# Head-stage parameter loads and weight folding rescheduled between queues, with the waits of the degree-root step rewritten

A Trainium2 kernel in raw Bass, reviewed for correctness before it was run.

## The reference

~~~python
import numpy as np
import jax
import jax.numpy as jnp
def _softmax(x, axis=-1):
    return jax.nn.softmax(x, axis=axis)
def _gelu(x):
    return jax.nn.gelu(x, approximate=True)
def _silu(x):
    return jax.nn.silu(x)
def _sigmoid(x):
    return jax.nn.sigmoid(x)
def _layernorm(x, axis=-1, eps=1e-05):
    m = jnp.mean(x, axis=axis, keepdims=True)
    v = jnp.var(x, axis=axis, keepdims=True)
    return (x - m) / jnp.sqrt(v + eps)
def _scatter_add(tgt, idx, src, axis=0):
    return tgt.at[idx].add(src)
def _segment_sum(src, seg, n):
    return jax.ops.segment_sum(src, seg, n)
kernel_name = 'mk_gnn_resnorm_d4_gnn_r16_d107ea'
def setup_inputs(seed: int=0):
    np.random.seed(seed)
    _w = jnp.asarray
    def _rec_inputs():
        import jax
        import jax.numpy as jnp
        _gk = jax.random.key(seed)
        x = -0.000202 + 1 * jax.random.normal(jax.random.fold_in(_gk, 1), (6250, 64), jnp.float32)
        src = jax.random.randint(jax.random.fold_in(_gk, 2), (200000,), 0, 6250, jnp.int32)
        dst = jax.random.randint(jax.random.fold_in(_gk, 3), (200000,), 0, 6250, jnp.int32)
        _o = jnp.argsort(dst, stable=True)
        src = src[_o]
        dst = dst[_o]
        edge_attr_16 = 0.000254156 + 0.999948 * jax.random.normal(jax.random.fold_in(_gk, 11), (200000, 16), jnp.float32)
        edge_weight = jax.random.uniform(jax.random.fold_in(_gk, 13), (200000,), jnp.float32, 0.0, 0.999999)
        edge_weight_n2 = jax.random.uniform(jax.random.fold_in(_gk, 14), (200000,), jnp.float32, 0.0, 0.999999)
        return (x, src, dst, edge_attr_16, edge_weight, edge_weight_n2)
    x, src, dst, edge_attr_16, edge_weight, edge_weight_n2 = _rec_inputs()
    def _L0_gnn_setup():
        import jax, jax.numpy as jnp
        import numpy as np
        N = 6250
        E = 100000
        F_IN = 64
        HID = 128
        OUT = 64
        def _sage(x, src, dst, Wn, bn, Wr):
            msg = x[src]
            agg = jax.ops.segment_sum(msg, dst, num_segments=N)
            deg = jax.ops.segment_sum(jnp.ones((src.shape[0],), x.dtype), dst, num_segments=N)
            mean = agg / jnp.maximum(deg, 1.0)[:, None]
            return mean @ Wn + bn + x @ Wr
        key = jax.random.key(seed)
        ks = jax.random.split(key, 12)
        s = lambda k, i, o: jax.random.normal(k, (i, o), jnp.float32) / np.sqrt(i)
        x = jax.random.normal(ks[0], (N, F_IN), jnp.float32)
        edge_index = jax.random.randint(ks[1], (2, E), 0, N, dtype=jnp.int64)
        return {'x': x, 'edge_index': edge_index, 'W1n': s(ks[2], F_IN, HID), 'b1n': jnp.zeros((HID,), jnp.float32), 'W1r': s(ks[3], F_IN, HID), 'Wl1': s(ks[4], F_IN, HID), 'bl1': jnp.zeros((HID,), jnp.float32), 'W2n': s(ks[5], HID, OUT), 'b2n': jnp.zeros((OUT,), jnp.float32), 'W2r': s(ks[6], HID, OUT), 'Wl2': s(ks[7], HID, OUT), 'bl2': jnp.zeros((OUT,), jnp.float32)}
    _L0_gnn_all = _L0_gnn_setup()
    _L0_gnn_in = {k: v for k, v in _L0_gnn_all.items() if k in ('W1n', 'b1n', 'W1r', 'Wl1', 'bl1', 'W2n', 'b2n', 'W2r', 'Wl2', 'bl2')}
    del _L0_gnn_all
    def _L1_gnn_setup():
        import jax, jax.numpy as jnp
        import numpy as np
        N_NODES = 6250
        N_EDGES = 100000
        D_FEAT = 64
        key = jax.random.key(seed)
        k1, k2 = jax.random.split(key)
        x = jax.random.normal(k1, (N_NODES, D_FEAT), dtype=jnp.float32)
        edge_index = jax.random.randint(k2, (2, N_EDGES), 0, N_NODES, dtype=jnp.int64)
        return {'x': x, 'edge_index': edge_index}
    _L1_gnn_all = _L1_gnn_setup()
    _L1_gnn_in = {k: v for k, v in _L1_gnn_all.items() if k in ()}
    del _L1_gnn_all
    def _L2_gnn_setup():
        import jax, jax.numpy as jnp
        import numpy as np
        N, E, D_IN, D_OUT = (4096, 65536, 64, 64)
        EPS = 1e-08
        key = jax.random.key(seed)
        ks = jax.random.split(key, 8)
        h = jax.random.normal(ks[0], (N, D_IN), dtype=jnp.float32)
        edge_index = jax.random.randint(ks[1], (2, E), 0, N, dtype=jnp.int64 if jax.config.jax_enable_x64 else jnp.int32)
        adj_v = jax.random.uniform(ks[2], (E,), dtype=jnp.float32)
        deg_v = jax.random.uniform(ks[3], (E,), dtype=jnp.float32)
        W = jax.random.normal(ks[4], (D_IN, D_OUT), dtype=jnp.float32) / np.sqrt(D_IN)
        b = jax.random.normal(ks[5], (D_OUT,), dtype=jnp.float32) * 0.01
        deg_coeff = jnp.array([0.5, 0.0], dtype=jnp.float32)
        coeff_param = jnp.zeros((3,), dtype=jnp.float32)
        scale_param = 2.0 * jnp.ones((1,), dtype=jnp.float32)
        return {'h': h, 'edge_index': edge_index, 'adj_v': adj_v, 'deg_v': deg_v, 'W': W, 'b': b, 'deg_coeff': deg_coeff, 'coeff_param': coeff_param, 'scale_param': scale_param}
    _L2_gnn_all = _L2_gnn_setup()
    _L2_gnn_in = {k: v for k, v in _L2_gnn_all.items() if k in ('W', 'b', 'deg_coeff', 'coeff_param', 'scale_param')}
    del _L2_gnn_all
    def _L3_gnn_setup():
        import jax, jax.numpy as jnp
        import numpy as np
        N, E, C, CE = (3125, 50000, 64, 16)
        NEG_SLOPE = 0.2
        key = jax.random.key(seed)
        k1, k2, k3, k4, k5 = jax.random.split(key, 5)
        x = jax.random.normal(k1, (N, C), dtype=jnp.float32)
        edge_index = jax.random.randint(k2, (2, E), 0, N, dtype=jnp.int64)
        edge_attr = jax.random.normal(k3, (E, CE), dtype=jnp.float32)
        bw = float(np.sqrt(6.0 / C))
        W = jax.random.uniform(k4, (C, C), minval=-bw, maxval=bw, dtype=jnp.float32)
        ba = float(np.sqrt(6.0 / (2 * C + CE)))
        w_att = jax.random.uniform(k5, (1, 2 * C + CE), minval=-ba, maxval=ba, dtype=jnp.float32)
        bias = jnp.zeros((C,), dtype=jnp.float32)
        return {'x': x, 'edge_index': edge_index, 'edge_attr': edge_attr, 'W': W, 'w_att': w_att, 'bias': bias}
    _L3_gnn_all = _L3_gnn_setup()
    _L3_gnn_in = {k: v for k, v in _L3_gnn_all.items() if k in ('W', 'w_att', 'bias')}
    del _L3_gnn_all
    return {'x': x, 'src': src, 'dst': dst, 'edge_attr_16': edge_attr_16, 'edge_weight': edge_weight, 'edge_weight_n2': edge_weight_n2, 'L0_gnn_W1n': _L0_gnn_in['W1n'], 'L0_gnn_b1n': _L0_gnn_in['b1n'], 'L0_gnn_W1r': _L0_gnn_in['W1r'], 'L0_gnn_Wl1': _L0_gnn_in['Wl1'], 'L0_gnn_bl1': _L0_gnn_in['bl1'], 'L0_gnn_W2n': _L0_gnn_in['W2n'], 'L0_gnn_b2n': _L0_gnn_in['b2n'], 'L0_gnn_W2r': _L0_gnn_in['W2r'], 'L0_gnn_Wl2': _L0_gnn_in['Wl2'], 'L0_gnn_bl2': _L0_gnn_in['bl2'], 'L2_gnn_W': _L2_gnn_in['W'], 'L2_gnn_b': _L2_gnn_in['b'], 'L2_gnn_deg_coeff': _L2_gnn_in['deg_coeff'], 'L2_gnn_coeff_param': _L2_gnn_in['coeff_param'], 'L2_gnn_scale_param': _L2_gnn_in['scale_param'], 'L3_gnn_W': _L3_gnn_in['W'], 'L3_gnn_w_att': _L3_gnn_in['w_att'], 'L3_gnn_bias': _L3_gnn_in['bias']}
def reference(x, src, dst, edge_attr_16, edge_weight, edge_weight_n2, L0_gnn_W1n, L0_gnn_b1n, L0_gnn_W1r, L0_gnn_Wl1, L0_gnn_bl1, L0_gnn_W2n, L0_gnn_b2n, L0_gnn_W2r, L0_gnn_Wl2, L0_gnn_bl2, L2_gnn_W, L2_gnn_b, L2_gnn_deg_coeff, L2_gnn_coeff_param, L2_gnn_scale_param, L3_gnn_W, L3_gnn_w_att, L3_gnn_bias):
    import jax
    import jax.numpy as jnp
    def _L0_gnn_ref(x, edge_index, W1n, b1n, W1r, Wl1, bl1, W2n, b2n, W2r, Wl2, bl2):
        import jax, jax.numpy as jnp
        import numpy as np
        N = 6250
        E = 100000
        F_IN = 64
        HID = 128
        OUT = 64
        def _sage(x, src, dst, Wn, bn, Wr):
            msg = x[src]
            agg = jax.ops.segment_sum(msg, dst, num_segments=N)
            deg = jax.ops.segment_sum(jnp.ones((src.shape[0],), x.dtype), dst, num_segments=N)
            mean = agg / jnp.maximum(deg, 1.0)[:, None]
            return mean @ Wn + bn + x @ Wr
        src, dst = (edge_index[0], edge_index[1])
        h = _sage(x, src, dst, W1n, b1n, W1r) + (x @ Wl1 + bl1)
        h = jax.nn.relu(h)
        out = _sage(h, src, dst, W2n, b2n, W2r) + (h @ Wl2 + bl2)
        return out
    def _L1_gnn_ref(x, edge_index):
        import jax, jax.numpy as jnp
        import numpy as np
        N_NODES = 6250
        N_EDGES = 100000
        D_FEAT = 64
        src, dst = (edge_index[0], edge_index[1])
        n = x.shape[0]
        deg = jax.ops.segment_sum(jnp.ones_like(dst, dtype=x.dtype), dst, num_segments=n)
        deg_inv_sqrt = jnp.where(deg > 0, jax.lax.rsqrt(jnp.maximum(deg, 1.0)), 0.0)
        norm = deg_inv_sqrt[src] * deg_inv_sqrt[dst]
        msgs = x[src] * norm[:, None]
        out = jax.ops.segment_sum(msgs, dst, num_segments=n)
        return out
    def _L2_gnn_ref(h, edge_index, adj_v, deg_v, W, b, deg_coeff, coeff_param, scale_param):
        import jax, jax.numpy as jnp
        import numpy as np
        N, E, D_IN, D_OUT = (4096, 65536, 64, 64)
        EPS = 1e-08
        n_nodes = h.shape[0]
        Wh = h @ W + b
        row, col = (edge_index[0], edge_index[1])
        sc = jax.nn.softplus(deg_coeff[0] * deg_v + deg_coeff[1])
        Wr = Wh[row]
        Wc = Wh[col]
        dot = jnp.sum(Wr * Wc, axis=-1)
        nr = jnp.sqrt(jnp.sum(Wr * Wr, axis=-1))
        nc = jnp.sqrt(jnp.sum(Wc * Wc, axis=-1))
        sim = dot / jnp.maximum(nr * nc, EPS)
        sim_pos = jax.nn.relu(sim)
        sim_neg = -jax.nn.relu(-sim)
        no_diag = (row != col).astype(Wh.dtype)
        base = adj_v * sc * no_diag
        prop_pos = jax.ops.segment_sum((base * sim_pos)[:, None] * Wc, row, num_segments=n_nodes)
        prop_neg = jax.ops.segment_sum((base * sim_neg)[:, None] * Wc, row, num_segments=n_nodes)
        coeff = jax.nn.softmax(coeff_param)
        scale = jax.nn.softplus(scale_param)
        return scale * (coeff[0] * prop_pos + coeff[1] * prop_neg + coeff[2] * Wh)
    def _L3_gnn_ref(x, edge_index, edge_attr, W, w_att, bias):
        import jax, jax.numpy as jnp
        import numpy as np
        N, E, C, CE = (3125, 50000, 64, 16)
        NEG_SLOPE = 0.2
        n = x.shape[0]
        c = x.shape[1]
        ce = edge_attr.shape[1]
        h = x @ W
        src, dst = (edge_index[0], edge_index[1])
        x_i = h[dst]
        x_j = h[src]
        wa = w_att[0]
        alpha = x_i @ wa[:c] + edge_attr @ wa[c:c + ce] + x_j @ wa[c + ce:]
        alpha = jnp.where(alpha > 0, alpha, NEG_SLOPE * alpha)
        m = jax.ops.segment_max(alpha, dst, num_segments=n)
        m = jnp.where(jnp.isfinite(m), m, 0.0)
        a = jnp.exp(alpha - m[dst])
        s = jax.ops.segment_sum(a, dst, num_segments=n)
        a = a / (s[dst] + 1e-16)
        out = jax.ops.segment_sum(a[:, None] * x_j, dst, num_segments=n) + bias
        return out
    edge_index = jnp.stack([src, dst])
    x = _layernorm(x + _L0_gnn_ref(x, edge_index, L0_gnn_W1n, L0_gnn_b1n, L0_gnn_W1r, L0_gnn_Wl1, L0_gnn_bl1, L0_gnn_W2n, L0_gnn_b2n, L0_gnn_W2r, L0_gnn_Wl2, L0_gnn_bl2), axis=-1)
    x = _layernorm(x + _L1_gnn_ref(x, edge_index), axis=-1)
    x = _layernorm(x + _L2_gnn_ref(x, edge_index, edge_weight, edge_weight_n2, L2_gnn_W, L2_gnn_b, L2_gnn_deg_coeff, L2_gnn_coeff_param, L2_gnn_scale_param), axis=-1)
    x = _layernorm(x + _L3_gnn_ref(x, edge_index, edge_attr_16, L3_gnn_W, L3_gnn_w_att, L3_gnn_bias), axis=-1)
    return x
_drawn_inputs = setup_inputs
def setup_inputs(seed=0):
    import zlib
    import numpy as np
    out = dict(_drawn_inputs(seed))
    spreads = {'L0_gnn_b1n': (0.0, 0.1),
     'L0_gnn_bl1': (0.0, 0.1),
     'L0_gnn_b2n': (0.0, 0.1),
     'L0_gnn_bl2': (0.0, 0.1),
     'L2_gnn_coeff_param': (0.0, 0.8),
     'L3_gnn_bias': (0.0, 0.1)}
    factors = {'edge_attr_16': 3.026,
     'edge_weight_n2': 6.414,
     'L2_gnn_b': 4.115,
     'L2_gnn_deg_coeff': 3.222,
     'L3_gnn_w_att': 3.242}
    for name, (base, spread) in spreads.items():
        noise = np.random.default_rng([zlib.crc32(name.encode()), seed]).standard_normal(out[name].shape)
        drawn = base * np.exp(spread * noise) if base else spread * noise
        out[name] = jnp.asarray(drawn.astype(out[name].dtype))
    for name, factor in factors.items():
        out[name] = (out[name] * factor).astype(out[name].dtype)
    return out
~~~

## The kernel before

This version passed the check below.

Parts that the change does not touch are left out, as marked.

~~~python
from contextlib import ExitStack
import numpy as np
import concourse.bass as bass
from concourse import mybir
F32 = mybir.dt.float32
I32 = mybir.dt.int32
BF16 = mybir.dt.bfloat16
ALU = mybir.AluOpType
ACT = mybir.ActivationFunctionType
AX = mybir.AxisListType.X
P = 128
N = 6250
E = 200000
D = 64
NB = 49
NP = P * NB
LASTN = N - (NB - 1) * P
C = 1568
LASTE = E - (P - 1) * C
EP = P * C
ZROW = EP
K = 48
W = 66
TR = NP + P
NC = NB * NB
NK = EP // 32
KB = C // 32
NF = 10
CH = 36
CP = CH // 2
BIG = 1e30
BLOCKS = [(k, min(K, C - k)) for k in range(0, C, K)]
NBK = len(BLOCKS)
ADDR = bass.IndirectOffsetOnAxis
FORCE = 0.0
# ... lines 36 to 42 left out
def gnn_kernel(nc, x, src, dst, eattr, ew, ew2, W1n, b1n, W1r, Wl1, bl1, W2n, b2n, W2r, Wl2, bl2,
               W2g, b2g, dcoef, cpar, spar, W3, watt, bias3, out):
    with ExitStack() as ctx:
        def sb(name, shape, dt=F32):
            return ctx.enter_context(nc.sbuf_tensor(name, shape, dt))
        def sem(name):
            return Sem(ctx.enter_context(nc.semaphore(name)))
        def dram(name, shape, dt=F32):
            return nc.dram_tensor(name, shape, dt, kind="Internal").ap()
        S64 = dram("S64", (EP + 1, D))
        S66 = dram("S66", (EP + 1, W))
        AXD = dram("AXD", (EP + NP, 1))
# ... lines 55 to 58 left out
        ACC = dram("ACC", (TR, D))
        AD = dram("AD", (NB, P, NB * P), BF16)
        ROWS = dram("ROWS", (NC, 2, P), BF16)
        ROWS3 = dram("ROWS3", (2, NB, NB * P), BF16)
        OND = dram("OND", (NB, P, NB * P), BF16)
        OSD = dram("OSD", (NB, P, NB * P), BF16)
        REC = dram("REC", (NK + 4 * CH, NF * 32), BF16)
        BE = dram("BE", (2, EP))
        ENDS = dram("ENDS", (2, EP), I32)
        MSK = dram("MSK", (NB, NB, 2, P), BF16)
        U = sb("U", [P, 20800])
        EDG = sb("EDG", [P, 6 * C])
# ... lines 71 to 73 left out
        X = sb("X", [P, NB, D])
        A = sb("A", [P, NB, W])
        T = sb("T", [P, NB, W])
        MISC = sb("MISC", [P, 13 * P])
        trilo, triup, triin, onesf, Wst, W2c, wtmp, small, small2 = (MISC[:, P * n:P * n + P] for n in range(9))
        catT, hT = (MISC[:, P * n:P * n + 2 * P].rearrange("p (a f) -> p a f", a=2) for n in (9, 11))
        ident = sb("ident", [P, P])
# ... lines 81 to 87 left out
        negp = sb("negp", [P, 1])
        bias1 = sb("bias1", [P, 2])
        bias1s = sb("bias1s", [P, 1])
        brow = sb("brow", [P, 3, D])
        Wg = sb("Wg", [D, D])
        W3s = sb("W3s", [D, D])
        war = sb("war", [P, 144])
        sc = sb("sc", [P, 48])
# ... lines 96 to 101 left out
        ps = [ctx.enter_context(nc.psum_tensor(f"ps{i}", [P, 512], F32)) for i in range(8)]
        Aflat = A[:, :, :].rearrange("p a b -> p (a b)")
        Tflat = T[:, :, :].rearrange("p a b -> p (a b)")
        E3v = E3[:, :, :, :].rearrange("p i f j -> p i j f")
        cat = [small, small2]
        def bc(ap, shape):
            return ap.to_broadcast(shape)
# ... lines 109 to 120 left out
        RB = part(4 * C, KB * NF * 16).bitcast(BF16).rearrange("p (k f) -> p k f", f=NF)
        RW = part(4 * C, KB * NF * 16).bitcast(I32).rearrange("p (k w) -> p k w", w=NF // 2)
# ... lines 123 to 131 left out
        KE, NEB = 98, 8
        EBLOCKS = [(k, min(KE, C - k)) for k in range(0, C, KE)]
        NEA = len(EBLOCKS)
        RUNS = [(0, 14), (14, 28), (28, 42), (42, KB)]
        RUNB = [-(-32 * b1 // KE) for _, b1 in RUNS]
# ... lines 137 to 139 left out
        POOLED = (4, 5, 6, 8, 9, 10, 12, 13, 15)
        wrow = ps[6][:, 0:16]
        iota1 = edge[:, 0:2, :].rearrange("p a b -> p (a b)")[:, 0:64].bitcast(BF16)
        pad_src, pad_dst = sem("pad_src"), sem("pad_dst")
        ld_edges, ld_w, ld_x, ld_par = sem("ld_edges"), sem("ld_w"), sem("ld_x"), sem("ld_par")
        consts, filled, const_b = sem("consts"), sem("filled"), sem("const_b")
        arg_in, arg_out = sem("arg_in"), sem("arg_out")
        ints, field_a, att_a, att_d = sem("ints"), sem("field_act"), sem("attribute_act"), sem("attribute_dve")
        split_in = sem("split_in")
        cnt_in, cnt_mm, idx_ok = sem("cnt_in"), sem("cnt_mm"), sem("idx_ok")
        rec_st, side_st = sem("rec_stored"), sem("side_stored")
        ea_used = sem("ea_used")
        ea_ld = [sem(f"ea_ld{i}") for i in range(NEB)]
        war_ld, weighted, packed = sem("war_ld"), sem("attribute_weighted"), sem("fields_packed")
        def rows_of(d):
            return d[0:(P - 1) * C].rearrange("(p k) -> p k", k=C), d[(P - 1) * C:E].rearrange("(p k) -> p k", p=1)
        def attribute_loads(b):
            return 16 * sum(3 if LASTE > EBLOCKS[r][0] else 2 for r in range(b % NEB, b + 1, NEB))
        def attributes_loaded(eng, b):
            k0, n = EBLOCKS[b]
            i = b % NEB
            for p0, p1 in ((0, 112), (112, P - 1)):
                ea_ld[i].by(eng.dma_start(
                    eab[i][p0:p1, 0:n, :], eattr[p0 * C:p1 * C, :].rearrange("(p k) f -> p k f", k=C)[:, k0:k0 + n, :]), 16)
            nl = max(0, min(n, LASTE - k0))
            if nl:
                ea_ld[i].by(eng.dma_start(
                    eab[i][P - 1:P, 0:nl, :],
                    eattr[(P - 1) * C + k0:(P - 1) * C + k0 + nl, :].rearrange("(p k) f -> p k f", p=1)), 16)
        def head_sp(sp):
            for tile, d, k in ((srci, src, pad_src), (dsti, dst, pad_dst)):
                sp.wait_ge(k.at, 2 if k is pad_src else 1)
                whole, last = rows_of(d)
                ld_edges.by(sp.dma_start(tile[0:112, :], whole[0:112, :]), 16)
                ld_edges.by(sp.dma_start(tile[112:P - 1, :], whole[112:P - 1, :]), 16)
                ld_edges.by(sp.dma_start(tile[P - 1:P, 0:LASTE], last), 16)
            sp.wait_ge(filled.at, 2)
            for tile, d in ((Wt1, ew), (Wt2, ew2)):
                whole, last = rows_of(d)
                ld_w.by(sp.dma_start(tile[0:112, :], whole[0:112, :]), 16)
                ld_w.by(sp.dma_start(tile[112:P - 1, :], whole[112:P - 1, :]), 16)
                ld_w.by(sp.dma_start(tile[P - 1:P, 0:LASTE], last), 16)
            for b in range(4, NEB):
                attributes_loaded(sp, b)
            sp.wait_ge(pad_dst.at, 2)
            for b in range(NEB, NEA):
                sp.wait_ge(ea_used.at, b - NEB + 1)
                attributes_loaded(sp, b)
                if b == NEB + 1:
                    sp.wait_ge(filled.at, 3)
                    rec_st.by(sp.dma_start(REC[NK:NK + 4 * CH, :].rearrange("r f -> (r f)").rearrange("(p k) -> p k", p=P), fill), 16)
                    sp.wait_ge(ld_edges.at, 96)
                    for f, plane in ((0, srci), (1, dsti)):
                        side_st.by(sp.dma_start(ENDS[f].rearrange("(p k) -> p k", k=C), plane), 16)
            ld_x.by(sp.dma_start(X[:, 0:NB - 1, :], node_rows(x[0:(NB - 1) * P, :])), 16)
            ld_x.by(sp.dma_start(X[0:LASTN, NB - 1, :], x[(NB - 1) * P:N, :]), 16)
            sp.wait_ge(split_in.at, 1)
            side_st.by(sp.dma_start(BE[0].rearrange("(p k) -> p k", k=C), base), 16)
            sp.wait_ge(ea_used.at, NEA)
            side_st.by(sp.dma_start(BE[1].rearrange("(p k) -> p k", k=C), ea), 16)
        def head_act(act):
            for dstap, srcap in ((war[:, :], watt[0, :].partition_broadcast(P)), (sc[:, 0:2], dcoef.partition_broadcast(P)),
                                 (sc[:, 2:5], cpar.partition_broadcast(P)), (sc[:, 5:6], spar.partition_broadcast(P))):
                war_ld.by(act.dma_start(dstap, srcap), 16)
            for b in range(2):
                attributes_loaded(act, b)
            for dstap, srcap in ((Wst[0:D, :], W1n), (Wst[D:P, :], W1r),
                                 (wtmp[D:P, :], Wl1), (W2c[:, 0:D], W2n), (W2c[:, D:P], W2r), (small[:, 0:D], Wl2),
                                 (bias1[:, 0:1], b1n.rearrange("(p a) -> p a", a=1)),
                                 (bias1[:, 1:2], bl1.rearrange("(p a) -> p a", a=1)),
                                 (brow[:, 0, :], b2n.partition_broadcast(P)), (small2[:, 0:D], bl2.partition_broadcast(P)),
                                 (brow[:, 1, :], b2g.partition_broadcast(P)), (brow[:, 2, :], bias3.partition_broadcast(P)),
                                 (Wg[:, :], W2g), (W3s[:, :], W3)):
                ld_par.by(act.dma_start(dstap, srcap), 16)
            for b in range(2, 4):
                attributes_loaded(act, b)
            act.wait_ge(arg_in.at, 1)
            arg_out.by(act.activation(sc[:, 8:11], sc[:, 8:11], ACT.Exp))
            act.wait_ge(arg_in.at, 2)
            arg_out.by(act.activation(sc[:, 13:14], sc[:, 13:14], ACT.Exp))
            act.wait_ge(arg_out.at, 2)
            arg_out.by(act.activation(sc[:, 13:14], sc[:, 13:14], ACT.Ln, bias=1.0))
            act.wait_ge(ints.at, 1)
            field_a.by(act.activation(dstf, it[1], ACT.Copy))
            for i in (0, 2, 3):
                field_a.by(act.activation(it[i].bitcast(F32), it[i], ACT.Relu, bias=1.0))
            act.wait_ge(arg_in.at, 3)
            ac.by(act.activation(base, Wt2, ACT.Abs))
            act.wait_ge(ac.at, ac.n)
            ac.by(act.activation(base, base, ACT.Exp, scale=-1.0))
            act.wait_ge(ac.at, ac.n)
            arg_out.by(act.activation(base, base, ACT.Ln, bias=1.0))
            def attribute_field(q, m):
                c0, c1 = 32 * RUNS[q][0], 32 * RUNS[q][1]
                if m:
                    act.wait_ge(att_d.at, 2 * q + m)
                else:
                    act.wait_ge(ea_used.at, RUNB[q])
                att_a.by(act.activation(RB[:, c0:c1, 5 + 2 * m], (rem[1] if m else ea)[:, c0:c1], ACT.Copy))
            def stored(q):
                b0, b1 = RUNS[q]
                act.wait_ge(field_a.at, 7)
                act.wait_ge(packed.at, packed.o + 2)
                act.wait_ge(att_a.at, 3 * q + 3)
                rec_st.by(act.dma_start(REC[0:NK, :].rearrange("(p b) f -> p b f", p=P)[:, b0:b1, :],
                                        RB.rearrange("p (b e) f -> p b (e f)", e=32)[:, b0:b1, :]), 16)
            act.wait_ge(split_in.at, 1)
            field_a.by(act.activation(RB[:, :, 4], base, ACT.Copy))
            attribute_field(0, 0)
            act.wait_ge(split_in.at, 2)
            field_a.by(act.activation(RB[:, :, 6], rem[0], ACT.Copy))
# ... lines 251 to 295 left out
        def head_dve(dve):
# ... lines 297 to 322 left out
            attributes(1)
            dve.wait_ge(ld_w.at, 96)
            arg_in.by(dve.tensor_scalar(Wt2, Wt2, sc[:, 0:1], sc[:, 1:2], ALU.mult, ALU.add))
            dve.wait_ge(ints.at, 1)
            dv.by(dve.tensor_copy(samp, it[1].rearrange("p (b e) -> p b e", e=32)[:, :, 31]))
            dve.wait_ge(dv.at, dv.n)
            dve.wait_ge(consts.at, 17)
            lessv = less.rearrange("p (j b) -> p j b", b=KB)
            dv.by(dve.tensor_tensor(lessv, bc(samp.unsqueeze(1), [P, NB, KB]), bc(iotaf[:, 0:NB].unsqueeze(2), [P, NB, KB]), ALU.is_lt))
            dve.wait_ge(dv.at, dv.n)
            cnt_in.by(dve.tensor_reduce(cnt, lessv, AX, ALU.add))
            attributes(2)
            dv.by(dve.memset(first[:, NB:NB + 1], float(NK)))
            dv.by(dve.tensor_scalar(sc[:, 21:22], iotap[:, :], 4.0, None, ALU.mult))
            dve.wait_ge(cnt_mm.at, 1)
            dve.wait_ge(dv.at, dv.n)
            dv.by(dve.tensor_copy(first[:, 0:NB], ps[7][:, 0:NB]))
            dve.wait_ge(dv.at, dv.n)
            idx_ok.by(dve.tensor_scalar(idx, first[:, 0:NB], sc[:, 21:22], None, ALU.add))
            dv.by(dve.tensor_tensor(span, first[:, 1:NB + 1], first[:, 0:NB], ALU.subtract))
            dv.by(dve.scalar_tensor_tensor(triub[:, :], ident[:, :], 256.0, triup, ALU.mult, ALU.add))
            dv.by(dve.memset(sc[:, 40:41], -256.0))
            dv.by(dve.memset(sc[:, 41:42], -1.0))
            dv.by(dve.tensor_copy(identb[:, :], ident[:, 0:CH]))
            dve.wait_ge(dv.at, dv.n)
            const_b.by(dve.tensor_reduce(sc[:, 38:39], span, AX, ALU.max))
            dve.wait_ge(arg_out.at, 1)
            dv.by(dve.tensor_reduce(sc[:, 11:12], sc[:, 8:11], AX, ALU.add))
            dve.wait_ge(dv.at, dv.n)
            dv.by(dve.reciprocal(sc[:, 12:13], sc[:, 11:12]))
            dve.wait_ge(arg_out.at, 3)
            dv.by(dve.scalar_tensor_tensor(sc[:, 14:15], sc[:, 5:6], 0.0, sc[:, 13:14], ALU.max, ALU.add))
            dve.wait_ge(dv.at, dv.n)
            dv.by(dve.tensor_tensor(sc[:, 15:16], sc[:, 14:15], sc[:, 12:13], ALU.mult))
            dve.wait_ge(dv.at, dv.n)
            dv.by(dve.tensor_scalar(sc[:, 16:19], sc[:, 8:11], sc[:, 15:16], None, ALU.mult))
            dve.wait_ge(ld_par.at, 16 * 14)
            dv.by(dve.tensor_tensor(Wst[D:P, :], Wst[D:P, :], wtmp[D:P, :], ALU.add))
            dv.by(dve.tensor_tensor(W2c[:, D:P], W2c[:, D:P], small[:, 0:D], ALU.add))
            dv.by(dve.tensor_tensor(brow[:, 0, :], brow[:, 0, :], small2[:, 0:D], ALU.add))
            dv.by(dve.tensor_tensor(bias1s[:, :], bias1[:, 0:1], bias1[:, 1:2], ALU.add))
            attributes(3)
            dve.wait_ge(field_a.at, 4)
            for f, i in ((0, 0), (1, 2)):
                dv.by(dve.tensor_scalar(it[i], it[i], 16, None, ALU.logical_shift_right))
            dve.wait_ge(dv.at, dv.n)
            for f, low, high in ((0, it[0], dstf.bitcast(I32)), (1, it[2], it[3])):
                packed.by(dve.tensor_tensor(RW[:, :, f], low, high, ALU.bitwise_or))
            dve.wait_ge(arg_out.at, 4)
            dv.by(dve.scalar_tensor_tensor(base, Wt2, 0.0, base, ALU.max, ALU.add))
            dve.wait_ge(dv.at, dv.n)
            dv.by(dve.tensor_tensor(base, base, Wt1, ALU.mult))
            dv.by(dve.tensor_tensor(Wt2, srci, dsti, ALU.not_equal))
            dve.wait_ge(dv.at, dv.n)
            split_in.by(dve.tensor_tensor(base, base, Wt2, ALU.mult))
            def attribute_rest(q, m):
                c0, c1 = 32 * RUNS[q][0], 32 * RUNS[q][1]
                dve.wait_ge(att_a.at, 3 * q + m + 1)
                if m:
                    dve.wait_ge(att_d.at, 2 * q + 1)
                att_d.by(dve.tensor_tensor(rem[1][:, c0:c1], (rem[1] if m else ea)[:, c0:c1], RB[:, c0:c1, 5 + 2 * m], ALU.subtract))
            for b in range(4, 6):
                attributes(b)
            dve.wait_ge(field_a.at, 5)
            split_in.by(dve.tensor_tensor(rem[0], base, RB[:, :, 4], ALU.subtract))
            attribute_rest(0, 0)
            for b in range(6, 8):
                attributes(b)
            dve.wait_ge(field_a.at, 6)
            dve.wait_ge(split_in.at, 2)
            split_in.by(dve.tensor_tensor(rem[0], rem[0], RB[:, :, 6], ALU.subtract))
            attribute_rest(0, 1)
            for b in range(8, 10):
                attributes(b)
            attribute_rest(1, 0)
            attributes(10)
            attribute_rest(1, 1)
            for b in range(11, 14):
                attributes(b)
            attribute_rest(2, 0)
            attributes(14)
            attribute_rest(2, 1)
            attributes(15)
            attribute_rest(3, 0)
            attribute_rest(3, 1)
        G_ = [part(640 * i, 640).bitcast(BF16).rearrange("p (e f) -> p e f", f=NF) for i in range(2)]
        o2 = 1280
        LT = [t.bitcast(BF16) for t in (part(o2, 180), part(o2 + 180, 180), EDG[:, 9180:9360])]
        NL = len(LT)
        L_ = [l[:, 0:4 * CP].rearrange("p (f c k) -> p f c k", f=2, k=2) for l in LT]
        LF = [l[:, 4 * CP:2 * NF * CP].rearrange("p (c f k) -> p c f k", f=8, k=2) for l in LT]
        o2 += 360
        OH = [part(o2 + 882 * i, 882).bitcast(BF16).rearrange("p (c i k) -> p c i k", c=CP, k=2) for i in range(2)]
        o2 += 1764
        HC = CP // 2
        OHR = [part(o2 + 1152 * i, 1152).bitcast(BF16).rearrange("p (c r k) -> p c r k", c=HC, k=2) for i in range(2)]
        o2 += 2304
        FR = [part(o2 + 3528 * i, 3528).bitcast(BF16).rearrange("p (c f i k) -> p c f i k", c=HC, f=8, k=2) for i in range(2)]
        o2 += 7056
        NPW = 2
        prow = [part(o2 + 3136 * i, 3136).bitcast(BF16) for i in range(NPW)]
        assert o2 + 6272 <= 20800
        XW = 3 * D + 1
        Xs = EDG[:, 0:4729].bitcast(BF16)[:, 0:NB * XW].rearrange("p (b f) -> p b f", f=XW)
        Xs3 = Xs[:, :, 0:3 * D].rearrange("p b (s f) -> p b s f", s=3)
        NHB = 3
        NH7, GH = 7, 7 * P
        HOT = [EDG[:, 4730 + 896 * i:4730 + 896 * i + 896].bitcast(BF16).rearrange("p (s c r) -> p s c r", s=2, r=P) for i in range(NHB)]
        OS, OD = ([h[:, s, :, :] for h in HOT] for s in range(2))
        rst = [EDG[:, 7802 + P * i:7802 + P * i + P].bitcast(BF16) for i in range(2)]
        RK = EDG[:, 8058:8940].bitcast(BF16).rearrange("p (j c k) -> p j c k", j=NB, k=2)
# ... lines 434 to 443 left out
        LAST = NB + 4
# ... lines 445 to 456 left out
        over_in, over_t, bounds_t = on(war_ld, 64), on(weighted, len(POOLED)), on(packed, 2)
        root_in, root_out = on(ea_ld[6], attribute_loads(6 + NEB)), on(ea_ld[7], attribute_loads(7 + NEB))
        ad_st = [sem(f"ad_st{i}") for i in range(NPW)]
        rw_st = [sem(f"rw_st{i}") for i in range(2)]
# ... lines 461 to 471 left out
        def pairs_pool(pool):
            def biased(i):
                pool.wait_ge(t_out.at, i + 1)
                x_in.by(pool.tensor_tensor(X[:, i, :], X[:, i, :], xadd[i % 2], ALU.add))
                pool.wait_ge(x_in.at, i + 1)
                x_ok.by(pool.tensor_tensor(X[:, i, :], X[:, i, :], brow[:, 0, :], ALU.add))
            pool.wait_ge(rec_st.at, 16 * (len(RUNS) + 1))
            pool.wait_ge(idx_ok.at, 1)
# ... lines 480 to 489 left out
        def pairs_act(act):
# ... lines 491 to 502 left out
            def dense(i, n):
# ... lines 504 to 515 left out
                elif n == 7:
                    act.wait_ge(hid.at, i + 1)
                    if i >= 2:
                        act.wait_ge(outp.at, i - 1)
                    relu.by(act.activation(hT[:, q, :], ps[7][:, P:2 * P], ACT.Relu, bias=bias1s[:, :]))
                elif n == 9:
                    act.wait_ge(outp.at, i + 1)
# ... lines 523 to 597 left out
            act.wait_ge(root_in.at, root_in.o + 1)
            root_out.by(act.activation(nod[:, 0, :], nod[:, 1, :], ACT.Sqrt))
        def pairs_pe(pe):
            def records(j):
# ... lines 602 to 673 left out
            def dense(i, n):
# ... lines 675 to 680 left out
                elif n == 6:
                    pe.wait_ge(cat_ev.at, i + 1)
                    hid.by(pe.matmul(ps[7][:, P:2 * P], Wst, catT[:, q, :], start=True, stop=True))
                elif n == 8:
                    pe.wait_ge(relu.at, i + 1)
                    outp.by(pe.matmul(ps[7][:, 2 * P:3 * P], hT[:, q, :], W2c, start=True, stop=True))
                elif n == 2:
                    if i:
# ... lines 689 to 832 left out
                    dv.by(dve.tensor_scalar(nod[:, 1, i:i + 1], ps[6][:, 3 * D:XW], 1.0, None, ALU.max))
                    own()
                    summed.by(dve.reciprocal(rdeg[:, i:i + 1], nod[:, 1, i:i + 1]))
            for t in range(LAST):
                j, jb, e, i, d = at_step(t)
                if t == 1:
                    node_terms()
                if t == NB + 3:
                    overflow()
                for n in range(NG4):
                    if j is not None:
                        if n == 0:
                            sources(j)
                        elif n in (4, 9):
                            ranks(j, (4, 9).index(n))
                    if jb is not None:
                        if n in (0, 5):
                            rank_hots(jb, (0, 5).index(n))
                        elif n in (1, 6):
                            fields(jb, (1, 6).index(n), 0, 5)
                        elif n in (3, 8):
                            fields(jb, (3, 8).index(n), 5, HC)
                    if d is not None:
                        dense(d, n)
                    if i is not None and (n % 2 or n == 0):
                        hots(i, (n + 1) // 2)
            own()
            root_in.by(dve.tensor_scalar(nod[:, 5, :], deg[:, :], 0.5, None, ALU.is_ge))
            dve.wait_ge(over_t.at, over_t.o + 1)
            bounds_t.by(dve.tensor_reduce(sc[0:1, 35:36], ps[0][0:1, 0:P], AX, ALU.max))
            dve.wait_ge(bounds_t.at, bounds_t.o + 1)
            dv.by(dve.tensor_scalar(flag[0:1, 0:1], sc[0:1, 35:36], FORCE, None, ALU.is_gt))
            own()
        def degree_roots(dve):
            dve.wait_ge(root_out.at, root_out.o + 1)
            root_out.by(dve.reciprocal(dis[:, :], nod[:, 0, :]))
            dve.wait_ge(root_out.at, root_out.o + 2)
            root_out.by(dve.tensor_tensor(dis[:, :], dis[:, :], nod[:, 5, :], ALU.mult))
            dve.wait_ge(root_out.at, root_out.o + 3)
            dve.wait_ge(x_ok.at, x_ok.o + NB)
        def pairs_settled(eng):
            for r in range(NPW):
                eng.wait_ge(ad_st[r].at, ad_st[r].n)
            for r in range(2):
                eng.wait_ge(rw_st[r].at, 32 * len(range(r, NB, 2)))
            eng.wait_ge(x_ok.at, x_ok.o + NB)
        def normalise(dve, bl, step, root_i, root_o, done, scratch=None):
            x_, t_ = X[:, bl, :], T[:, bl, 0:D] if scratch is None else scratch
            dve.wait_ge(step.at, step.n)
            step.by(dve.tensor_reduce(nod[:, 0, bl], x_, AX, ALU.add))
            dve.wait_ge(step.at, step.n)
            step.by(dve.tensor_scalar(nod[:, 0, bl], nod[:, 0, bl], 1.0 / D, None, ALU.mult))
            dve.wait_ge(step.at, step.n)
            step.by(dve.tensor_tensor(x_, x_, wide(nod[:, 0, :], bl), ALU.subtract))
            dve.wait_ge(step.at, step.n)
            step.by(dve.tensor_tensor(t_, x_, x_, ALU.mult))
            dve.wait_ge(step.at, step.n)
            step.by(dve.tensor_reduce(nod[:, 1, bl], t_, AX, ALU.add))
            dve.wait_ge(step.at, step.n)
            root_i.by(dve.tensor_scalar(nod[:, 1, bl], nod[:, 1, bl], 1.0 / D, 1e-5, ALU.mult, ALU.add))
            dve.wait_ge(root_o.at, root_i.n)
            step.by(dve.reciprocal(nod[:, 3, bl], nod[:, 2, bl]))
            dve.wait_ge(step.at, step.n)
            done.by(dve.tensor_tensor(x_, x_, wide(nod[:, 3, :], bl), ALU.mult))
            dve.wait_ge(done.at, done.n)
        def square_root(act, bl, root_i, root_o):
            act.wait_ge(root_i.at, root_o.n + 1)
            root_o.by(act.activation(nod[:, 2, bl], nod[:, 1, bl], ACT.Sqrt))
        def attention_rows(dve, bl, step, done, scratch=None):
            g = [P, bl.stop - bl.start, D]
            s_ = A[:, bl, 0:D] if scratch is None else scratch
            step.by(dve.tensor_tensor(s_, T[:, bl, 0:D], bc(war[:, 80:144].unsqueeze(1), g), ALU.mult))
            dve.wait_ge(step.at, step.n)
            step.by(dve.tensor_reduce(T[:, bl, D], s_, AX, ALU.add))
            dve.wait_ge(step.at, step.n)
# ... lines 908 to 911 left out
        GB = 7
        NA = 3
        NGB = NB // GB
# ... lines 915 to 929 left out
        TINY = 2.0 ** -126
# ... lines 931 to 996 left out
        def passes_pe(pe):
            def due(i):
                g, b = due_steps(i)
                if g is not None:
                    project_mm(pe, g * GB - 1, Wg, (0, 1, 2, 3), pj_ev, pj_mm, pj_out)
                if b is not None:
                    project_pe(pe, b, Wg, (0, 1, 2, 3), NGB + b // GB + 1, pj_t, pj_ev, pj_mm, pj_out)
            def row(s, g0, g1):
                p, r, q = s // NB, s % NA, 4 + s % 4
# ... lines 1006 to 1029 left out
            for i in range(NB, NB + GB):
                due(i)
            project_mm(pe, NB - 1, Wg, (0, 1, 2, 3), pj_ev, pj_mm, pj_out)
        def passes_act(act):
            def due(i):
# ... lines 1035 to 1073 left out
        def passes_dve(dve):
# ... lines 1075 to 1081 left out
            def lift(b):
                dve.wait_ge(pj_mm.at, b + 1)
                pj_out.by(dve.tensor_tensor(T[:, b, 0:D], ps[2 + b % 2][:, 0:D], brow[:, 1, :], ALU.add))
            def norms(g):
                bl = slice(GB * g, GB * g + GB)
# ... lines 1087 to 1141 left out
        G = GB
        NQ = NB // G
        NG = NB * NQ
        NR = 6
# ... lines 1146 to 1149 left out
        VD = EDG[:, 0:3 * G * D * NV3].rearrange("p (v s e) -> p v s e", v=NV3, s=3)
        VH = EDG[:, 0:3 * G * D * NV3].bitcast(BF16).rearrange("p (v s e h) -> p v s e h", v=NV3, s=3, h=2)[:, :, :, :, 1]
# ... lines 1152 to 1160 left out
        NOS = len(osp)
        OSn = [o.bitcast(BF16).rearrange("p (c r) -> p c r", r=P) for o in osp]
        Wc = part(upper, 2 * NB * 65).rearrange("p (a b f) -> p a b f", a=2, f=65)
        KA = 3
# ... lines 1165 to 1170 left out
        NU = (NG + 1) // 2
        DOTS = {1: 0, 3: 2, 6: 4}
        p3_t, p3_ev, p3_mm, p3_out = sem("p3_t"), sem("p3_ev"), sem("p3_mm"), sem("p3_out")
        att, t5_st, ax_st = sem("att"), sem("t5_st"), sem("ax_st")
        NLAST = 49 * (NGB - 1) + 64 + 10 + 4 * (GB - 1) + 1
# ... lines 1176 to 1188 left out
        ULAST = (NG - NQ) // 2
# ... lines 1190 to 1196 left out
        def pairs3_sp(sp):
            def columns(n):
                r, c0 = n % NR, G * n
                if n >= NR:
                    sp.wait_ge(r_got.at, n - NR + 1)
                rows_ld[r].by(sp.dma_start(rw[r], ROWS[c0:c0 + G, :, :].rearrange("c f r -> (c f r)").partition_broadcast(P)), 16)
            def hots(m):
                if m >= 4:
# ... lines 1205 to 1217 left out
        def pairs3_pool(pool):
            def values(u):
# ... lines 1220 to 1224 left out
                for m0, w in ((ms[0], 2),) if one else ((m, 1) for m in ms):
                    j, i0, v = m0 // NQ, G * (m0 % NQ), m0 % NV3
                    W_ = Wc[:, j % 2, i0:i0 + w * G, 0:D].rearrange("p (w k) f -> p w k f", w=w)[:, :, KA:G, :]
# ... lines 1228 to 1236 left out
        def pairs3_pe(pe):
# ... lines 1238 to 1269 left out
            for n in range(NLAST):
# ... lines 1271 to 1275 left out
                if b is not None:
                    project_pe(pe, b, W3s, (6, 7), 2 * NGB + b // GB + 1, p3_t, p3_ev, p3_mm, p3_out)
                if g is not None:
                    project_mm(pe, GB * g + GB - 1, W3s, (6, 7), p3_ev, p3_mm, p3_out)
        def pairs3_act(act):
            def columns(n):
# ... lines 1282 to 1326 left out
        def pairs3_dve(dve):
# ... lines 1328 to 1332 left out
            def products(n):
                h, j, i0 = n % 2, n // NQ, G * (n % NQ)
                W_ = Wc[:, j % 2, i0:i0 + G, :]
                R_ = ps[2 + h][:, 0:65 * G].rearrange("p (k f) -> p k f", f=65)
# ... lines 1337 to 1412 left out
        NT = G * NB
        LASTT = NT + 27 + 15
        Ws3 = EDG[:, 0:NB * 98].bitcast(BF16)[:, 0:NB * 195].rearrange("p (b s f) -> p b s f", s=3, f=65)
        NRL, NRW = 5, 5
        drow2 = [EDG[:, NB * 98 + 896 * i:NB * 98 + 896 * (i + 1)].bitcast(BF16) for i in range(NRL)]
        NHR = 18
        H = [part(G * 65 * i, G * 65).rearrange("p (b f) -> p b f", f=65) for i in range(NHR)]
        Hp = part(G * 65 * (NHR - G), NB * 65).rearrange("p (b f) -> p b f", f=65)
        o4 = NHR * G * 65
        NV = 4
# ... lines 1423 to 1430 left out
        NOD = len(odp)
# ... lines 1432 to 1454 left out
        RI = Tflat[:, 896:1190].bitcast(BF16).rearrange("p (d f h) -> p d f h", f=6, h=2)[:, :, :, 1]
# ... lines 1456 to 1477 left out
        GV, GR = (), ()
# ... lines 1479 to 1493 left out
        def pairs4_sp(sp):
            def sources(u):
# ... lines 1496 to 1498 left out
                elif u == 4:
                    sp.wait_ge(pre_d.at, G)
                slo_ld[r].by(sp.dma_start(srow2[r][:, 0:n], srcs[2 * G * P * u:2 * G * P * u + n].partition_broadcast(P)), 16)
            def targets(u):
                r, n = u % NRL, cells(u)
                if u >= NRL:
                    sp.wait_ge(alg.at, alg.o + freed(u) + 1)
                dlo_ld[r].by(sp.dma_start(drow2[r][:, 0:n], dsts[2 * G * P * u:2 * G * P * u + n].partition_broadcast(P)), 16)
            def freed(u):
                return (2 * (u - NRL) + 1) // G
# ... lines 1509 to 1646 left out
        def pairs4_dve(dve):
# ... lines 1648 to 1677 left out
            def last_norm(u):
# ... lines 1679 to 1692 left out
                elif q == 3:
                    dvf.by(dve.tensor_tensor(a_, a_, bc(brow[:, 2, :].unsqueeze(1), [P, GB, D]), ALU.add))
                elif q == 4:
                    dvf.by(dve.tensor_tensor(x_, x_, a_, ALU.add))
# ... lines 1697 to 1826 left out
        HB = 8
        NH = C // HB
# ... lines 1829 to 1910 left out
        def slow_pe(pe):
# ... lines 1912 to 1923 left out
            for t in range(3):
                pe.wait_ge(z_scan.at, (t + 1) * NBK)
                z_inc.by(pe.matmul(ps[7][:, 0:D], WmT[:, :], carry[:, 0, 0:D], start=True, stop=True))
                for b in range(NB if t == 0 else 0):
                    pe.wait_ge(z_cat.at, b + 1)
                    z_t.by(pe.transpose(ps[0][:, 0:P], small[:, :], ident[:, :]))
                    pe.wait_ge(z_ct.at, b + 1)
                    z_h.by(pe.matmul(ps[1][:, 0:P], Wst[:, :], catT[:, 0, :], start=True, stop=True))
                    pe.wait_ge(z_r.at, b + 1)
                    z_o.by(pe.matmul(ps[2][:, 0:P], hT[:, 0, :], W2c[:, :], start=True, stop=True))
            slow_project_pe(pe, 0, Wg)
            for b, (k0, n) in enumerate(BLOCKS):
                for k in range(n):
# ... lines 1937 to 1941 left out
                    z_sum.by(pe.matmul(ps[3][:, 0:D], same, ring1[:, k, 0:D], start=True, stop=True))
            slow_project_pe(pe, 1, W3s)
        def slow_project_act(act, n):
            for b in range(NB):
# ... lines 1946 to 1948 left out
        def slow_act(act):
            act.wait_ge(z_set_dve.at, NH + 2)
            z_droot.by(act.activation(nod[:, 0, :], nod[:, 1, :], ACT.Sqrt))
            for b in range(NB):
                act.wait_ge(z_h.at, b + 1)
                z_r.by(act.activation(hT[:, 0, :], ps[1][:, 0:P], ACT.Relu, bias=bias1s[:, :]))
            square_root(act, every, zl_i, zl_o)
            square_root(act, every, zl_i, zl_o)
# ... lines 1957 to 1961 left out
        def slow_dve(dve):
# ... lines 1963 to 1993 left out
            dve.wait_ge(dvs.at, dvs.n)
            z_zero.by(dve.memset(small, 0.0))
            dvs.by(dve.tensor_tensor(cont[:, 1:C], dstf[:, 1:C], dstf[:, 0:C - 1], ALU.is_equal))
            dve.wait_ge(z_set_pe.at, 2)
# ... lines 1998 to 2032 left out
            for t in range(3):
# ... lines 2034 to 2045 left out
                if t == 0:
                    dve.wait_ge(z_x.at, 32)
                    for b in range(NB):
                        if b:
                            dve.wait_ge(z_t.at, b)
                        dvs.by(dve.tensor_scalar(small[:, 0:D], A[:, b, 0:D], rdeg[:, b:b + 1], None, ALU.mult))
                        z_cat.by(dve.tensor_copy(small[:, D:P], X[:, b, :]))
                        dve.wait_ge(z_t.at, b + 1)
                        z_ct.by(dve.tensor_copy(catT[:, 0, :], ps[0][:, 0:P]))
# ... lines 2055 to 2057 left out
                        dve.wait_ge(z_x2.at, b + 1)
                        dvs.by(dve.tensor_tensor(X[:, b, :], X[:, b, :], brow[:, 0, :], ALU.add))
                    dve.wait_ge(dvs.at, dvs.n)
                    z_tab.by(dve.memset(T[:, :, D:W], 0.0))
# ... lines 2062 to 2069 left out
            for b in range(NB):
                dve.wait_ge(zp_mm.at, b + 1)
                zp_out.by(dve.tensor_tensor(T[:, b, 0:D], ps[1][:, 0:D], brow[:, 1, :], ALU.add))
            dve.wait_ge(zp_out.at, NB)
            dvs.by(dve.tensor_tensor(A[:, :, 0:D], T[:, :, 0:D], T[:, :, 0:D], ALU.mult))
# ... lines 2075 to 2078 left out
            for b, (k0, n) in enumerate(BLOCKS):
                RA, RC = ring0[:, 0:n, :], ring1[:, 0:n, :]
# ... lines 2081 to 2128 left out
        NRT = 5
# ... lines 2130 to 2141 left out
        L = carry[:, qL, :]
# ... lines 2143 to 2175 left out
        def tail_act(act):
# ... lines 2177 to 2179 left out
            act.wait_ge(join_dve.at, 1)
            join_act.by(act.activation(small2[:, :], small[:, :], ACT.Exp))
            act.wait_ge(join_dve.at, 5)
            join_act.by(act.activation(sc[:, 30:32], sc[:, 28:30], ACT.Exp))
            for g in range(NGB):
                square_root(act, slice(GB * g, GB * g + GB), lt_i, lt_o)
        def tail_pe(pe):
            pe.wait_ge(block_out.at, NBK)
            join_pe.by(pe.matmul(ps[5][:, 0:P], bc(L[:, 65:66], [P, P]), ident[:, :], start=True, stop=True))
            pe.wait_ge(join_dve.at, 2)
            join_pe.by(pe.transpose(ps[6][:, 0:P], small[:, :], ident[:, :]))
            pe.wait_ge(join_dve.at, 3)
            join_pe.by(pe.matmul(ps[5][:, 256:256 + 65], small2[:, :], L[:, 0:65], start=True, stop=True))
        def tail_dve(dve):
            dve.wait_ge(z_st.at, 80)
# ... lines 2195 to 2198 left out
            for b, (k0, n) in enumerate(BLOCKS):
                i, q = b % NRT, (b - 1) % 2
                R = ring[:, i, 0:n, :]
# ... lines 2202 to 2231 left out
            dve.wait_ge(join_pe.at, 1)
            dvt.by(dve.tensor_tensor(small[:, :], ps[5][:, 0:P], Wp[:, :], ALU.mult))
            dvt.by(dve.tensor_scalar(small2[:, :], Wp[:, :], BIG, -BIG, ALU.mult, ALU.add))
            dve.wait_ge(dvt.at, dvt.n)
            dvt.by(dve.tensor_tensor(small[:, :], small[:, :], small2[:, :], ALU.add))
            dve.wait_ge(dvt.at, dvt.n)
            dvt.by(dve.tensor_reduce(sc[:, 26:27], small[:, :], AX, ALU.max))
            dve.wait_ge(dvt.at, dvt.n)
            join_dve.by(dve.tensor_scalar(small[:, :], small[:, :], sc[:, 26:27], 0.0, ALU.subtract, ALU.min))
            dve.wait_ge(join_act.at, 1)
            join_dve.by(dve.tensor_tensor(small[:, :], small2[:, :], Wp[:, :], ALU.mult))
            dve.wait_ge(join_pe.at, 2)
            join_dve.by(dve.tensor_copy(small2[:, :], ps[6][:, 0:P]))
            dve.wait_ge(first_got.at, 16)
            dvt.by(dve.tensor_tensor(sc[:, 27:28], inc[:, 65:66], sc[:, 26:27], ALU.max))
# ... lines 2247 to 2256 left out
            for g in range(NGB):
# ... lines 2258 to 2265 left out
                dve.wait_ge(dvt.at, dvt.n)
                dvt.by(dve.tensor_tensor(a_, a_, bc(brow[:, 2, :].unsqueeze(1), [P, GB, D]), ALU.add))
                dve.wait_ge(dvt.at, dvt.n)
                dvt.by(dve.tensor_tensor(x_, x_, a_, ALU.add))
# ... lines 2270 to 2358 left out
_INS = ['x', 'src', 'dst', 'edge_attr_16', 'edge_weight', 'edge_weight_n2', 'L0_gnn_W1n', 'L0_gnn_b1n', 'L0_gnn_W1r',
# ... lines 2360 to 2362 left out
def kernel(**inputs):
# ... lines 2364 to 2367 left out
    for name in _INS:
        a = np.ascontiguousarray(inputs[name])
        arrays[f"in_{name}_dram"] = a
        args.append(nc.dram_tensor(f"in_{name}_dram", a.shape, mybir.dt.from_np(a.dtype), kind="ExternalInput").ap())
    args.append(nc.dram_tensor("out_0_dram", (N, D), F32, kind="ExternalOutput").ap())
# ... lines 2373 to 2376 left out
~~~

## The change

The fourteen parameter loads leave the ACT queue and go to the SP queue, after attribute blocks 4 to 7. ACT then issues its four attribute blocks back to back and reaches its activations sooner. The vector engine folds the paired weights and biases later, after attribute block 9, so it does not stall on the parameters early in the head. The waits in `degree_roots`, which turns square roots of degrees into masked inverse roots, are restated as plain counts of the step's own increments.

~~~diff
--- before.py
+++ after.py
@@ -180,8 +180,16 @@
                 ld_w.by(sp.dma_start(tile[112:P - 1, :], whole[112:P - 1, :]), 16)
                 ld_w.by(sp.dma_start(tile[P - 1:P, 0:LASTE], last), 16)
             for b in range(4, NEB):
                 attributes_loaded(sp, b)
+            for dstap, srcap in ((Wst[0:D, :], W1n), (Wst[D:P, :], W1r),
+                                 (wtmp[D:P, :], Wl1), (W2c[:, 0:D], W2n), (W2c[:, D:P], W2r), (small[:, 0:D], Wl2),
+                                 (bias1[:, 0:1], b1n.rearrange("(p a) -> p a", a=1)),
+                                 (bias1[:, 1:2], bl1.rearrange("(p a) -> p a", a=1)),
+                                 (brow[:, 0, :], b2n.partition_broadcast(P)), (small2[:, 0:D], bl2.partition_broadcast(P)),
+                                 (brow[:, 1, :], b2g.partition_broadcast(P)), (brow[:, 2, :], bias3.partition_broadcast(P)),
+                                 (Wg[:, :], W2g), (W3s[:, :], W3)):
+                ld_par.by(sp.dma_start(dstap, srcap), 16)
             sp.wait_ge(pad_dst.at, 2)
             for b in range(NEB, NEA):
                 sp.wait_ge(ea_used.at, b - NEB + 1)
                 attributes_loaded(sp, b)
@@ -200,19 +208,9 @@
         def head_act(act):
             for dstap, srcap in ((war[:, :], watt[0, :].partition_broadcast(P)), (sc[:, 0:2], dcoef.partition_broadcast(P)),
                                  (sc[:, 2:5], cpar.partition_broadcast(P)), (sc[:, 5:6], spar.partition_broadcast(P))):
                 war_ld.by(act.dma_start(dstap, srcap), 16)
-            for b in range(2):
-                attributes_loaded(act, b)
-            for dstap, srcap in ((Wst[0:D, :], W1n), (Wst[D:P, :], W1r),
-                                 (wtmp[D:P, :], Wl1), (W2c[:, 0:D], W2n), (W2c[:, D:P], W2r), (small[:, 0:D], Wl2),
-                                 (bias1[:, 0:1], b1n.rearrange("(p a) -> p a", a=1)),
-                                 (bias1[:, 1:2], bl1.rearrange("(p a) -> p a", a=1)),
-                                 (brow[:, 0, :], b2n.partition_broadcast(P)), (small2[:, 0:D], bl2.partition_broadcast(P)),
-                                 (brow[:, 1, :], b2g.partition_broadcast(P)), (brow[:, 2, :], bias3.partition_broadcast(P)),
-                                 (Wg[:, :], W2g), (W3s[:, :], W3)):
-                ld_par.by(act.dma_start(dstap, srcap), 16)
-            for b in range(2, 4):
+            for b in range(4):
                 attributes_loaded(act, b)
             act.wait_ge(arg_in.at, 1)
             arg_out.by(act.activation(sc[:, 8:11], sc[:, 8:11], ACT.Exp))
             act.wait_ge(arg_in.at, 2)
@@ -355,13 +353,8 @@
             dve.wait_ge(dv.at, dv.n)
             dv.by(dve.tensor_tensor(sc[:, 15:16], sc[:, 14:15], sc[:, 12:13], ALU.mult))
             dve.wait_ge(dv.at, dv.n)
             dv.by(dve.tensor_scalar(sc[:, 16:19], sc[:, 8:11], sc[:, 15:16], None, ALU.mult))
-            dve.wait_ge(ld_par.at, 16 * 14)
-            dv.by(dve.tensor_tensor(Wst[D:P, :], Wst[D:P, :], wtmp[D:P, :], ALU.add))
-            dv.by(dve.tensor_tensor(W2c[:, D:P], W2c[:, D:P], small[:, 0:D], ALU.add))
-            dv.by(dve.tensor_tensor(brow[:, 0, :], brow[:, 0, :], small2[:, 0:D], ALU.add))
-            dv.by(dve.tensor_tensor(bias1s[:, :], bias1[:, 0:1], bias1[:, 1:2], ALU.add))
             attributes(3)
             dve.wait_ge(field_a.at, 4)
             for f, i in ((0, 0), (1, 2)):
                 dv.by(dve.tensor_scalar(it[i], it[i], 16, None, ALU.logical_shift_right))
@@ -393,8 +386,13 @@
             split_in.by(dve.tensor_tensor(rem[0], rem[0], RB[:, :, 6], ALU.subtract))
             attribute_rest(0, 1)
             for b in range(8, 10):
                 attributes(b)
+            dve.wait_ge(ld_par.at, 16 * 14)
+            dv.by(dve.tensor_tensor(Wst[D:P, :], Wst[D:P, :], wtmp[D:P, :], ALU.add))
+            dv.by(dve.tensor_tensor(W2c[:, D:P], W2c[:, D:P], small[:, 0:D], ALU.add))
+            dv.by(dve.tensor_tensor(brow[:, 0, :], brow[:, 0, :], small2[:, 0:D], ALU.add))
+            dv.by(dve.tensor_tensor(bias1s[:, :], bias1[:, 0:1], bias1[:, 1:2], ALU.add))
             attribute_rest(1, 0)
             attributes(10)
             attribute_rest(1, 1)
             for b in range(11, 14):
@@ -865,11 +863,11 @@
             own()
         def degree_roots(dve):
             dve.wait_ge(root_out.at, root_out.o + 1)
             root_out.by(dve.reciprocal(dis[:, :], nod[:, 0, :]))
-            dve.wait_ge(root_out.at, root_out.o + 2)
+            dve.wait_ge(root_out.at, 2)
             root_out.by(dve.tensor_tensor(dis[:, :], dis[:, :], nod[:, 5, :], ALU.mult))
-            dve.wait_ge(root_out.at, root_out.o + 3)
+            dve.wait_ge(root_out.at, 3)
             dve.wait_ge(x_ok.at, x_ok.o + NB)
         def pairs_settled(eng):
             for r in range(NPW):
                 eng.wait_ge(ad_st[r].at, ad_st[r].n)
~~~

## The check

The check is the build for the chip, then a run in the instruction-level simulator with its race detector on. The run must end, and the outputs must be finite and agree with the reference within bounds. The ways it can end:

A. it passes
B. a data race: two accesses to the same memory (SBUF, PSUM or DRAM) that nothing orders, a PSUM bank conflict among them
C. a semaphore race: a wait that different increments can meet, or an increment or clear that is not ordered with a wait and can change what the wait sees
D. deadlock or hang: instructions wait on each other for ever, whether the build finds the cycle, the simulator stops, or the run times out
E. NaN or inf turns up in an output or on the way
F. wrong values: finite, but they differ from the reference by more than the check allows
G. a read of memory that was never written or still holds another tile's data, or an access out of bounds
H. the build refuses the kernel: no space, an operand or instruction that the hardware rules do not allow, or a check of the builder such as low-precision accumulation
I. the chip stops the program with an error

## The review, before the run

**Degree-root waits (least trusted).** `root_out` is not a fresh semaphore. It is defined by `root_in, root_out = on(ea_ld[6], attribute_loads(6 + NEB)), on(ea_ld[7], attribute_loads(7 + NEB))`. It therefore counts on top of what the attribute DMAs left in `ea_ld[7]`.

The offset can be worked out:
- LASTE = 200000 − 127·1568 = 864.
- Slot 7 serves blocks 7 and 15. Block 7 starts at 686, below 864, so it has three DMAs. Block 15 starts at 1470, so it has two.
- The offset is 16·(3+2) = 80.

The thresholds in `degree_roots` are absolute, as the unchanged first wait `root_out.o + 1` = 81 shows. `over_in = on(war_ld, 64)` agrees: four loads of 16 each.

Step by step on the vector engine:
1. The wait for 81 passes when ACT's `Sqrt` into `nod[:, 0, :]` completes.
2. `reciprocal(dis[:, :], nod[:, 0, :])` is issued and raises the semaphore to 82 on completion.
3. `dve.wait_ge(root_out.at, 2)` passes at once, because the value is already at least 81. The old threshold was 82, which only the reciprocal can supply.
4. `tensor_tensor(dis[:, :], dis[:, :], nod[:, 5, :], ALU.mult)` reads and overwrites `dis` while the reciprocal's write is unobserved.
5. `dve.wait_ge(root_out.at, 3)` is equally empty; it should be 83. This wait does not show the product complete.

The only other wait in `degree_roots` is on `x_ok`, which Pool increments. It says nothing about the DVE writes to `dis`. No `own()` or `dv` wait stands between the two instructions, and neither of them increments `dv`.

Being on one engine does not order them. The Trainium skill's VectorE page says the pipeline drain does not make a same-engine read-after-write safe and that a semaphore is needed. This kernel puts such a wait after every dependent DVE instruction. A race detector should report an unordered write and read of `dis`.

Finite wrong values could follow on the chip, but the detector should speak first. A semaphore-race report is less likely: the wait for 81 has already observed all 80 DMA increments, so those arrivals are no longer in doubt.

**Parameter loads on SP.** The count is unchanged: 14 DMAs × 16 = 224, and `dve.wait_ge(ld_par.at, 16 * 14)` needs all of them. Destinations and shapes are identical. The old loads were issued without waits, so no early use of these buffers can have depended on their coming late. Safe.

**Deadlock.** SP issues the parameters before `sp.wait_ge(ea_used.at, b - NEB + 1)`. The DVE's wait for them after block 9 therefore depends on nothing later in SP. Blocks 8 and 9 need only early `ea_used` increments. Safe.

**Attribute rings.** ACT still issues blocks 0–3 and SP blocks 4–15. The per-slot counts from `attribute_loads` are unchanged. Safe.

**Folding moved later.** The DVE waits for `ld_par` before the four additions. They touch disjoint outputs and none reads another's result. In the shown code `wtmp`, `small` and `small2` have no other use between the old place and the new one.

**Consumers of the folded weights.** `Wst`, `W2c`, `bias1s` and `brow` are used in the pairs stage. PE's `hid` waits on `cat_ev`, and the node work upstream goes through `own()` after later `dv` increments. Pool's `brow[:, 0, :]` sits behind `t_out`. `dv.n` is counted as code is emitted, so the move does not break its thresholds. Likely safe, although the body of `own()` is not shown.

**`nod[:, 5, :]`.** It is written with `root_in`, ACT waits on that, and DVE waits on ACT. Ordered.

**Numerics, space and operands.** No arithmetic, dtype or allocation changes.

Chances: A 5%, B 83%, C 6%, D 1%, E 1%, F 2%, G 1%, H 0.5%, I 0.5%.

Forecast: B.

## The result

The version failed with a data race.

~~~text
RaceCondition: Single-core race (core 0)
READ(dis) without proper synchronization with prior op WRITE(dis) which is DVE instruction #1227, but this READ is only synchronized with DVE instructions through #1224.
Prior Instruction I-128654 : DVE Reciprocal wait:S[ea_ld7]>=81 out=[dt.float32@dis_set:[[49, 128], [1, 49]]] in=[dt.float32@nod_set:[[392, 128], [1, 49]]]  update:S[ea_ld7]++1
Current Instruction I-128656 : DVE TensorTensor wait:S[ea_ld7]>=2 out=[dt.float32@dis_set:[[49, 128], [1, 49]]] in=[dt.float32@dis_set:[[49, 128], [1, 49]], dt.float32@nod_set+245:[[392, 128], [1, 49]]] op=AluOpType.mult  update:S[ea_ld7]++1
~~~

## The repair

A later version passed the same check. Against the failing version:

~~~diff
--- before.py
+++ after.py
@@ -858,21 +858,21 @@
             root_in.by(dve.tensor_scalar(nod[:, 5, :], deg[:, :], 0.5, None, ALU.is_ge))
             dve.wait_ge(over_t.at, over_t.o + 1)
             bounds_t.by(dve.tensor_reduce(sc[0:1, 35:36], ps[0][0:1, 0:P], AX, ALU.max))
             dve.wait_ge(bounds_t.at, bounds_t.o + 1)
             dv.by(dve.tensor_scalar(flag[0:1, 0:1], sc[0:1, 35:36], FORCE, None, ALU.is_gt))
             own()
         def degree_roots(dve):
             dve.wait_ge(root_out.at, root_out.o + 1)
             root_out.by(dve.reciprocal(dis[:, :], nod[:, 0, :]))
-            dve.wait_ge(root_out.at, 2)
+            dve.wait_ge(root_out.at, root_out.o + 2)
             root_out.by(dve.tensor_tensor(dis[:, :], dis[:, :], nod[:, 5, :], ALU.mult))
-            dve.wait_ge(root_out.at, 3)
+            dve.wait_ge(root_out.at, root_out.o + 3)
             dve.wait_ge(x_ok.at, x_ok.o + NB)
         def pairs_settled(eng):
             for r in range(NPW):
                 eng.wait_ge(ad_st[r].at, ad_st[r].n)
             for r in range(2):
                 eng.wait_ge(rw_st[r].at, 32 * len(range(r, NB, 2)))
             eng.wait_ge(x_ok.at, x_ok.o + NB)
         def normalise(dve, bl, step, root_i, root_o, done, scratch=None):
             x_, t_ = X[:, bl, :], T[:, bl, 0:D] if scratch is None else scratch
~~~

## Why

**The fault.** It lies in `degree_roots`, where two waits lost their offset:

- `dve.wait_ge(root_out.at, 2)`, before the multiply
- `dve.wait_ge(root_out.at, 3)`, after it

**Why 2 and 3 are empty.** `root_out` is not a fresh semaphore. It is made by `on(ea_ld[7], attribute_loads(7 + NEB))`, so it goes on counting where the attribute loads of ring slot 7 stopped.

That slot serves blocks 7 and 15. With `LASTE` = 200000 − 127·1568 = 864, block 7 (start 686) needs three DMAs and block 15 (start 1470) needs two. The offset `root_out.o` is therefore 16·5 = 80. The tool confirms it: the reciprocal waits on `S[ea_ld7]>=81`, which is `root_out.o + 1`.

**Order of events on DVE.**
1. The wait for 81 passes once ACT's `Sqrt` has completed.
2. The reciprocal is issued. It writes `dis` and raises the semaphore to 82 only when it completes.
3. The multiply carries `wait:S[ea_ld7]>=2`. The semaphore already stands at 81, so this wait holds nothing back.
4. The multiply reads `dis`, also its output, with nothing proving that the reciprocal has written it.

This is the tool's message. The write is DVE instruction #1227, while the read is synchronised with DVE only through #1224. The old threshold, 82, could be reached only by the reciprocal's own increment.

**The repair.** It restores `root_out.o + 2` and `root_out.o + 3`, that is 82 and 83, and changes nothing else. The first line removes the reported race, since the multiply now starts only after the reciprocal's completion increment. The second makes DVE wait for the multiply's own increment before it goes on. This is a cure and does not merely silence the check: each threshold again can be met only by the completion of the instruction whose result is needed.

**What had nothing to do with it.** The fourteen parameter loads moved to SP, ACT issuing `for b in range(4)`, and the folding of weights after attribute block 9 all remain in the repaired version, which passed.

**What is not settled.** The tool reported one race, on the multiply. Whether the wait for 3 alone would have been reported is not run; it depends on the next access to `dis`, in lines left out. What instruction #1224 is also does not appear.

## On a chip

Harm on a chip is possible but not run: the multiply could read old contents of `dis`, giving wrong inverse roots with no error. The Trainium skill's page "VectorE: DVE Perf Modes" reports stale reads measured on trn2 between consecutive vector instructions with no semaphore (a [P,1] result used as the next scalar operand, and a copy of the tail of a tile just written; not this access pattern), and the satisfied wait for 2 is no better than none. How many of the 49 columns would be stale is shown by nothing here.

## The review in hindsight

The review was right in letter, place and mechanism. The deciding step was refusing to read `root_out` as a new semaphore: it went to the `on(ea_ld[7], ...)` definition, worked out the offset 80, and saw that 2 is met before the reciprocal starts. The tool's `>=81` and `>=2` on `ea_ld7` match that arithmetic exactly.

It also closed the way out of assuming that one engine's program order suffices, and cleared the large moved blocks, which the passing repair bears out. Its treatment of the wait for 3 is reasoning only: the tool stopped at the multiply, so no run shows that second place failing.

## What to carry to other kernels

When a semaphore is reused under a second name, check whether the counts at its waits are absolute or relative to an offset, and put the real number beside each threshold. While nothing lowers or resets the semaphore, a threshold at or below a count that an earlier wait on the same engine has already established is an empty wait: it neither hangs nor adds any order. When a change moves much code and also rewrites a few thresholds, recompute those thresholds first. Two dependent instructions on the vector engine still need an explicit drain between them, or a wait that cannot be satisfied before the first one has completed.
